# A change to a kernel

A Trainium2 kernel in raw Bass. Each change is traced through the code before it is run; then its result is given, and at the end why.

## The inputs

From the reference program:

~~~python
kernel_name = 'mk_flamingo_gated_d2_seqx_r4_af06a6'
~~~

The reference program's inputs, by name, type and shape:

~~~text
x: float32 [2, 1024, 256]
ctx_2048: float32 [2, 77, 512]
mask_BxS2_if0: int32 [2, 77]
g_xattn: float32 [2]
g_ffn: float32 [2]
L0_xattn_W_in: float32 [256, 256]
L0_xattn_b_in: float32 [256]
L0_xattn_g_res: float32 [256]
L0_xattn_g_init: float32 [512]
L0_ffn_Wr: float32 [256, 8]
L0_ffn_br: float32 [8]
L0_ffn_W1: float32 [8, 256, 1024]
L0_ffn_b1: float32 [8, 1024]
L0_ffn_W2: float32 [8, 1024, 256]
L0_ffn_b2: float32 [8, 256]
L1_xattn_w_qkv: float32 [768, 256]
L1_xattn_w_proj: float32 [256, 256]
L1_xattn_b_proj: float32 [256]
L1_ffn_gate_w: float32 [32, 256]
L1_ffn_w1: float32 [32, 256, 192]
L1_ffn_w3: float32 [32, 256, 192]
L1_ffn_w2: float32 [32, 192, 256]
L1_ffn_e_bias: float32 [32]
~~~

## The kernel

This version passes the check below. Parts that the changes do not touch are left out, as marked.

~~~python
from contextlib import ExitStack, contextmanager
import numpy as np
import concourse.bass as bass
from concourse import mybir
F32 = mybir.dt.float32
BF16 = mybir.dt.bfloat16
F16 = mybir.dt.float16
U32 = mybir.dt.uint32
I32 = mybir.dt.int32
ALU = mybir.AluOpType
ACT = mybir.ActivationFunctionType
AX = mybir.AxisListType
P = 128
B, S, D = 2, 1024, 256
DK = D // P
NTOK = B * S
NTILE = NTOK // P
# ... lines 18 to 24 left out
NT1 = (NTOK * K1 - E1) // P + E1
# ... lines 26 to 64 left out
    def __init__(self, eng, sem, carrier=None):
        self.eng, self.sem, self.base, self.k, self.it, self.per, self.carrier = eng, sem, 0, 0, None, 0, carrier
# ... lines 67 to 98 left out
def make_env(nc, ctx, a, out):
# ... lines 100 to 107 left out
    e.sem = new_semaphore
# ... lines 109 to 129 left out
    e.token_u = sb("token_u", [P, NT1 + RING1], U32)
    e.row_u = sb("row_u", [P, NT0], U32)
    e.slot_u = sb("slot_u", [P, NTILE, K1], U32)
    e.gate = sb("gate", [P, NTILE, K1])
# ... lines 134 to 140 left out
    e.ps = ctx.enter_context(nc.psum_tensor("ps", [P, 8, HB], F32))
# ... lines 142 to 144 left out
    e.y = [dram("y0", [NTOK * K0 + P, D]), dram("y1", [NT1 * P, D])]
# ... lines 146 to 169 left out
    e.raw.gate = carve(RAW0 + (6 + DK) * D * 4, [D])
# ... lines 171 to 189 left out
def prepare(e):
    nc, a, ps = e.nc, e.a, e.ps
    sem = e.sem
# ... lines 193 to 213 left out
    earlier = buf([CL])[0:CL]
# ... lines 215 to 236 left out
    with nc.Block() as block:
# ... lines 238 to 304 left out
        def _(act):
            def copies(first, end):
                for n in range(first, end):
                    rows, dst, scale = turn[n][1:]
                    act.wait_ge(tr_raw, n + 1)
                    if scale is None:
                        nc.scalar.activation(dst, ps[:, TRB + n % NTR, 0:rows], ACT.Copy).then_inc(tr_done, 1)
                    else:
                        nc.scalar.activation(dst, ps[:, TRB + n % NTR, 0:rows], ACT.Copy, scale=scale).then_inc(tr_done, 1)
# ... lines 314 to 373 left out
def load_small(e, eng):
    a, raw = e.a, e.raw
    for dst, src in (
# ... lines 377 to 380 left out
        (raw.gate[0:E1, :], a["L1_ffn_gate_w"]),
# ... lines 382 to 392 left out
def later_turns(e):
    turn, raw = [], e.raw
    for dk in range(DK):
# ... lines 396 to 399 left out
        turn.append((raw.gate[0:E1, dk * P:(dk + 1) * P], E1, e.gateT[:, dk, :]))
# ... lines 401 to 415 left out
def mix_and_score(e):
    nc, ps, sem = e.nc, e.ps, e.sem
    xn_ready, xT_raw, xT_ready = sem("mix_xn_ready"), sem("mix_xT_raw"), sem("mix_xT_ready")
# ... lines 419 to 435 left out
    with nc.Block() as block:
# ... lines 437 to 481 left out
        def _(pe):
            for s in range(STEPS_ALL):
                i = s
                if i < NTILE:
                    pe.wait_ge(xn_ready, i + 1)
                    if i >= 2:
                        pe.wait_ge(xT_ready, i - 1)
# ... lines 489 to 492 left out
                if 0 <= j < NTILE:
                    pe.wait_ge(xT_ready, j + 1)
# ... lines 495 to 521 left out
        def _(act):
            for s in range(STEPS_ALL):
                i = s
                if i < NTILE:
                    if i >= U:
                        act.wait_ge(xT_raw, i - U + 1)
                    nc.scalar.activation(xn[:, i % U, :], e.x[:, i, :], ACT.Identity, scale=e.rstd[:, i:i + 1], bias=e.shift[:, i:i + 1]).then_inc(xn_ready, 1)
                j = s - 1
                if 0 <= j < NTILE:
# ... lines 531 to 533 left out
                    nc.scalar.activation(xT[:, j % 2, :, :].rearrange("p k t -> p (k t)"), ps[:, XB + j % 2, 0:D], ACT.Copy).then_inc(xT_ready, 1)
# ... lines 535 to 539 left out
                if 0 <= i < NTILE:
# ... lines 541 to 545 left out
                    nc.scalar.activation(zn[:, i % R, :], e.x[:, i, :], ACT.Identity, scale=e.rstd[:, i:i + 1], bias=e.shift[:, i:i + 1]).then_inc(zn_ready, 1)
                j = s - BEHIND - 1
                if 0 <= j < NTILE:
# ... lines 549 to 551 left out
                    nc.scalar.activation(zT[:, j % 2, :, :].rearrange("p k t -> p (k t)"), ps[:, ZB + j % 2, 0:D], ACT.Copy).then_inc(zT_ready, 1)
def route(e, layer):
    nc, ps, sem = e.nc, e.ps, e.sem
    ne, kk, nt = ((E0, K0, NT0), (E1, K1, NT1))[layer]
# ... lines 556 to 572 left out
    N, NQ = NTILE * ne, NTILE * kk
# ... lines 574 to 578 left out
    chosen = buf([kk, NTILE, ne], BF16)
# ... lines 580 to 585 left out
    slot = buf([NTILE, kk]); slot_i = buf([NTILE, kk]).bitcast(I32)
    part_i = buf([NTILE, kk]).bitcast(I32); part = buf([NTILE, kk]); minus_part = buf([NTILE, kk])
    tile_i = part_i; tile_f = e.tile_f = buf([NTILE, kk])
    row1 = buf([NTILE, kk]); minus_row1 = buf([NTILE, kk])
    choice_rows = NTOK if layer == 0 else 0
    spare = buf([1])
    w = buf([NTILE, kk]); tot = buf([NTILE])
# ... lines 593 to 604 left out
    with nc.Block() as block:
        @block.gpsimd
        def _(pool):
            g_ = nc.gpsimd
            g_.iota(row1, pattern=[[P, NTILE], [choice_rows, kk]], base=1, channel_multiplier=1, allow_small_or_imprecise_dtypes=True)
            g_.iota(minus_row1, pattern=[[-P, NTILE], [-choice_rows, kk]], base=-1, channel_multiplier=-1, allow_small_or_imprecise_dtypes=True)
            g_.iota(spare, pattern=[[0, 1]], base=NTOK * kk + 1, channel_multiplier=1, allow_small_or_imprecise_dtypes=True).then_inc(pool_step, 1)
# ... lines 612 to 618 left out
        def _(act):
# ... lines 620 to 622 left out
            else:
                nc.scalar.activation(sig, e.logits, ACT.Exp, scale=-1.0).then_inc(act_out, 1)
            if layer == 0:
                act.wait_ge(tr_raw, 1)
                nc.scalar.activation(e.b1T, ps[:, TRB, 0:E0 * HK0], ACT.Copy)
# ... lines 628 to 631 left out
            for t in range(TURNS):
# ... lines 633 to 637 left out
                for u in range(WA[t % 2]):
# ... lines 639 to 642 left out
                    nc.scalar.activation(row_is[t % 2][:, u, :], off[t % 2][:, u, :], ACT.Relu, bias=rf[:, q:q + 1], scale=mrf[:, q:q + 1]).then_inc(row_ready, 1)
        @block.vector
        def _(dve):
# ... lines 646 to 659 left out
            if layer == 0:
                ch(v.tensor_tensor(w, top[:, :, 0:kk], bc(top[:, :, 0], kk), ALU.subtract))
                v.engine_nop().then_inc(act_in, 1)
            ch(v.tensor_copy(topf, topi))
            picked = [topf[:, :, k] for k in range(kk)]
            if layer == 1:
                v.tensor_tensor(lows, topf[:, :, 0:kk:2], topf[:, :, 1:kk:2], ALU.min)
                ch(v.tensor_tensor(highs, topf[:, :, 0:kk:2], topf[:, :, 1:kk:2], ALU.max))
# ... lines 668 to 674 left out
            for k in range(kk):
                v.tensor_tensor(chosen[:, k], e.iota[:, 0:ne].unsqueeze(1).broadcast_to([P, NTILE, ne]), bc(picked[k], ne), ALU.is_equal)
            ch(v.memset(tot, 0.0))
            for k in range(1, kk - 1):
                ch(v.tensor_tensor(maskb, maskb if k > 1 else chosen[:, 0], chosen[:, k], ALU.add))
            v.tensor_tensor(maskb, maskb if kk > 2 else chosen[:, 0], chosen[:, kk - 1], ALU.add).then_inc(mask_ready, 1)
            if layer == 0:
# ... lines 682 to 684 left out
                ch(v.scalar_tensor_tensor(e.gate[:, :, 0:kk], w, e.tg[:, 2:3], bc(tot, kk), ALU.mult, ALU.mult))
# ... lines 686 to 698 left out
            for k in range(kk):
# ... lines 700 to 787 left out
def experts0_to_router1(e):
    nc, ps, sem = e.nc, e.ps, e.sem
    gathered = [sem(f"e0_gathered{r}") for r in range(RING0)]
    x_turned, xT_ready = sem("e0_x_turned"), sem("e0_xT_ready")
# ... lines 792 to 796 left out
    ZEROS = NT1 * D // (NT0 - 1)
    assert ZEROS * (NT0 - 1) == NT1 * D
# ... lines 799 to 811 left out
    with nc.Block() as block:
# ... lines 813 to 835 left out
        def _(pe):
# ... lines 837 to 844 left out
            def up(j, r, turn):
                pe.wait_ge(w1_in[r % 2], turn * (RING0 // 2 * 16) + (r // 2 + 1) * 16)
                pe.wait_ge(xT_ready, j + 1)
# ... lines 848 to 857 left out
                    if k == 0:
                        pe.wait_ge(low_ready, j * HALF + HALF)
                    if k == HALF:
                        pe.wait_ge(high_ready, j * HALF + HALF)
                    last = nc.tensor.matmul(ps[:, YB + r % 2, 0:D], hT[:, r % 2, k, :], e.w2[:, ex, k, :], start=(k == 0), stop=(k == HK0 - 1))
                last.then_inc(y_raw, 1)
            def body(j, r, turn, first, last):
                up(j, r, turn)
                if not last:
                    turn_x(j + 1, (r + 1) % RING0, turn + (r + 1) // RING0)
                if not first:
                    down(j - 1, (r - 1) % RING0)
            turn_x(0, 0, 0)
            tile_loop(pe, NT0, RING0, body)
            down(NT0 - 1, (NT0 - 1) % RING0)
            project.tensor(pe)
            attention.tensor(pe)
            output.tensor(pe)
        @block.scalar
        def _(act):
            def copy_x(j, r):
                act.wait_ge(x_turned, j + 1)
                nc.scalar.activation(xT[:, r % 2].rearrange("p k t -> p (k t)"), ps[:, XB, 0:D], ACT.Copy).then_inc(xT_ready, 1)
            def body(j, r, turn, first, last):
                if not last:
                    copy_x(j + 1, (r + 1) % RING0)
                ex = act.value_load(e.expert[0:1, bass.ds(j, 1)], min_val=0, max_val=E0 - 1)
                act.wait_ge(h_raw, j * 2 + 1)
                if at_least(j, 2):
                    act.wait_ge(y_raw, j - 1)
                for k in range(HALF):
                    nc.scalar.activation(hT[:, r % 2, k, :], chunk(r, k), ACT.Relu, bias=e.b1T[:, bass.ds(ex * HK0 + k, 1)]).then_inc(low_ready, 1)
            copy_x(0, 0)
            tile_loop(act, NT0, RING0, body)
            project.scalar(act)
            attention.scalar(act)
            output.scalar(act)
        @block.vector
        def _(dve):
            v = nc.vector
            def out(j, r, turn, fresh):
                ex = dve.value_load(e.expert[0:1, bass.ds(j, 1)], min_val=0, max_val=E0 - 1)
                if not fresh:
                    dve.wait_ge(y_stored, j * 16 - (RING0 - 1) * 16)
                v.tensor_copy(e.rcol[:, r:r + 1], e.row_u[:, bass.ds(j, 1)])
                dve.wait_ge(y_raw, j + 1)
                v.tensor_tensor(e.ysb[:, r, :], ps[:, YB + r % 2, 0:D], e.b2bc[:, ex, :], ALU.add).then_inc(y_ready, 1)
            def next_column(j, r):
                if not isinstance(j, int) or j + RING0 < NT0:
                    dve.wait_ge(x_turned, j + 1)
                    token_column(e, dve, j + RING0, r, tcol_ready)
            def body(j, r, turn, first, last):
                ex = dve.value_load(e.expert[0:1, bass.ds(j, 1)], min_val=0, max_val=E0 - 1)
                dve.wait_ge(h_raw, j * 2 + 2)
                if at_least(j, 2):
                    dve.wait_ge(y_raw, j - 1)
                for k in range(HALF, HK0):
                    v.tensor_scalar(hT[:, r % 2, k, :], chunk(r, k), e.b1T[:, bass.ds(ex * HK0 + k, 1)], 0.0, ALU.add, ALU.max).then_inc(high_ready, 1)
                if not last:
                    next_column(j + 1, (r + 1) % RING0)
                if not first:
                    out(j - 1, (r - 1) % RING0, turn if r else turn - 1, isinstance(j, int) and j <= RING0)
            for j in range(RING0):
                token_column(e, dve, j, j, tcol_ready)
            v.memset(zero, 0.0).then_inc(zero_set, 1)
            next_column(0, 0)
            tile_loop(dve, NT0, RING0, body)
            out(NT0 - 1, (NT0 - 1) % RING0, (NT0 - 1) // RING0, False)
            project.vector(dve)
            attention.vector(dve)
            output.vector(dve)
def experts1(e):
    nc, ps, sem = e.nc, e.ps, e.sem
    kk = K1
    gathered = [sem(f"e1_gathered{r}") for r in range(XRING)]
    w13_in = [sem(f"e1_w13_in{r}") for r in range(RING1)]
    x_turned, xT_ready = sem("e1_x_turned"), sem("e1_xT_ready")
    gu_raw, silu_ready, h_ready = sem("e1_gu_raw"), sem("e1_silu_ready"), sem("e1_h_ready")
    y_raw, y_ready, carrier = sem("e1_y_raw"), sem("e1_y_ready"), sem("e1_carrier")
    y_stored = [sem(f"e1_y_stored{r}") for r in range(RING1)]
# ... lines 938 to 943 stand in the diff
    hT = e.carve(o, [2, 2, P], base=e.scr); o += 2 * 2 * P * 4
    assert o <= E1_SCRATCH
    XB, GB, UB, YB = 0, 2, 4, 6
    LAG_Y = RING1 + 2
    NQ = NTILE * kk
    xg = e.carve(XG_AT, [XRING, D])
    scores = e.carve(YG_AT, [kk, NTILE * E1])
    w = e.carve(YG_AT + kk * NTILE * E1 * 4, [NTILE, kk])
    tot = e.carve(YG_AT + kk * NTILE * E1 * 4 + NQ * 4, [NTILE])
    latest = e.carve(YG_AT + kk * NTILE * E1 * 4 + NQ * 4 + NTILE * 4, [1])[0:NQ]
    rows = [e.carve(at, [D]) for at in range(YG_AT, LOGITS1_AT - D * 4 + 1, D * 4)]
    rows += [e.carve(at, [D], base=e.scr) for at in range(E1_SCRATCH, NTILE * D * 4, D * 4)]
    rows += [e.xg[:, r, :] for r in range(RING1)]
    rows += [e.carve(LOGITS1_AT + n * D * 4, [D]) for n in range(2)]
# ... lines 958 to 963 stand in the diff
        @block.gpsimd
        def _(pool):
            for j in range(NT1):
                n = max(j - XRING + 1, -(-(j - XHEAD) * 2 // 3))
                if n > 0:
                    pool.wait_ge(x_turned, n)
                    pool.sem_inc(carrier, 1)
                pool.indirect_dma_start(out=xg[:, j % XRING, :], out_offset=None, in_=e.xn[1],
                                        in_offset=bass.IndirectOffsetOnAxis(ap=e.token_u[:, j:j + 1], axis=0)).then_inc(gathered[j % XRING], 16)
            pool.wait_ge(need_ready, 1)
            pool.sem_inc(carrier, 1)
            for k in range(kk):
                for i in range(NTILE):
                    if k < kk - 1:
                        q = i * kk + k
                        last_tile = pool.value_load(e.need[0:1, q:q + 1], min_val=RING1 + 1, max_val=NT1 + RING1)
                        pool.wait_ge(y_ready, last_tile)
                        pool.sem_inc(carrier, 1)
                    elif i == 0:
                        pool.wait_ge(y_ready, NT1 + RING1)
                        pool.sem_inc(carrier, 1)
                    pool.indirect_dma_start(out=yg(i, k), out_offset=None, in_=e.y[1],
                                            in_offset=bass.IndirectOffsetOnAxis(ap=e.slot_u[:, i, k:k + 1], axis=0)).then_inc(got[k][i // 2], 16)
        @block.sync
        def _(sp):
            def load(j, r):
                ex = sp.value_load(e.expert[0:1, j:j + 1], min_val=0, max_val=E1 - 1)
                if j >= RING1:
                    sp.wait_ge(gu_raw, (j - RING1) * 2 + 2)
                for at, name in ((0, "L1_ffn_w1"), (I1, "L1_ffn_w3")):
                    sp.dma_start(e.w13[:, r, :, at:at + I1], e.a[name][bass.ds(ex, 1)].rearrange("e (k p) i -> p (e k) i", p=P)).then_inc(w13_in[r], 16)
            def store(j, r):
                sp.wait_ge(y_ready, j + 1)
                sp.dma_start(e.y[1][j * P:(j + 1) * P, :], e.ysb[:, r, :]).then_inc(y_stored[r], 16)
            for j in range(NT1):
                load(j, j % RING1)
                if j >= LAG_Y:
                    store(j - LAG_Y, (j - LAG_Y) % RING1)
            for j in range(NT1 - LAG_Y, NT1):
                store(j, j % RING1)
        @block.tensor
        def _(pe):
            def turn_x(j):
                pe.wait_ge(gathered[j % XRING], j // XRING * 16 + 16)
                for k in range(DK):
                    last = nc.tensor.transpose(ps[:, XB + j % 2, k * P:(k + 1) * P], xg[:, j % XRING, k * P:(k + 1) * P], e.ident[:])
                last.then_inc(x_turned, 1)
            def gate_up(j, r):
                pe.wait_ge(w13_in[r], j // RING1 * 32 + 32)
                pe.wait_ge(xT_ready, j + 1)
                for n in range(3):
                    for k in range(DK):
                        ins = nc.tensor.matmul(chunk(j, n), e.w13[:, r, k, n * P:(n + 1) * P], xT[:, j % 2, k, :], start=(k == 0), stop=(k == DK - 1))
                    if n != 1:
                        ins.then_inc(gu_raw, 1)
            def down(j):
                ex = pe.value_load(e.expert[0:1, j:j + 1], min_val=0, max_val=E1 - 1)
                if j >= 2:
                    pe.wait_ge(y_ready, j - 1)
                pe.wait_ge(h_ready, j + 1)
                for k, n in enumerate((IA, IB_PAD)):
                    last = nc.tensor.matmul(ps[:, YB + j % 2, 0:D], hT[0:n, j % 2, k, :], e.w2b[0:n, ex, k, :], start=(k == 0), stop=(k == 1))
                last.then_inc(y_raw, 1)
            nc.tensor.transpose(ps[0:NQ, YB, 0:P], e.tile_f.rearrange("p i k -> p (i k)"), e.ident[:]).then_inc(need_raw, 1)
            for j in range(2):
                turn_x(j)
            for j in range(NT1):
                if j >= 2:
                    pe.wait_ge(h_ready, j - 1)
                gate_up(j, j % RING1)
                if j == 1:
                    pe.wait_ge(need_max, 1)
                    nc.tensor.transpose(ps[0:1, YB + 1, 0:NQ], latest, e.ident[0:NQ, 0:NQ]).then_inc(need_raw, 1)
                if j == 2:
                    pe.wait_ge(e.w2_in, 32 * (E1 // W2_TURN))
                    pe.wait_ge(need_ready, 1)
                if j >= 2:
                    down(j - 2)
                if j < NT1 - 2:
                    turn_x(j + 2)
            for j in (NT1 - 2, NT1 - 1):
                down(j)
        @block.scalar
        def _(act):
            def copy_x(j):
                act.wait_ge(x_turned, j + 1)
                if j >= 2:
                    act.wait_ge(gu_raw, (j - 2) * 2 + 2)
                nc.scalar.activation(xT[:, j % 2].rearrange("p k t -> p (k t)"), ps[:, XB + j % 2, 0:D], ACT.Copy).then_inc(xT_ready, 1)
            for j in range(2):
                copy_x(j)
            for j in range(NT1):
                if j >= 2:
                    act.wait_ge(h_ready, j - 1)
                act.wait_ge(gu_raw, j * 2 + 1)
                nc.scalar.activation(silu[:, j % 2, 0, :], chunk(j, 0), ACT.Silu).then_inc(silu_ready, 1)
                act.wait_ge(gu_raw, j * 2 + 2)
# ... lines 1061 to 1066 stand in the diff
                act.dma_start(o[:, i, :], e.x[:, i, :]).then_inc(stored, 16)
            act.wait_ge(stored, 16 * NTILE)
        @block.vector
        def _(dve):
            v = nc.vector
            ch = Chain(dve, gate_step)
            def out(j):
                r = j % RING1
                if j >= RING1:
                    dve.wait_ge(y_stored[r], j // RING1 * 16)
                if j >= NT1:
                    v.engine_nop().then_inc(y_ready, 1)
                else:
                    dve.wait_ge(y_raw, j + 1)
                    v.tensor_copy(e.ysb[:, r, :], ps[:, YB + j % 2, 0:D]).then_inc(y_ready, 1)
            v.memset(hT[IB:IB_PAD, :, 1, :], 0.0)
            for k in range(kk):
                ins = v.tensor_tensor(scores[:, k].rearrange("p (i e) -> p i e", e=E1), e.chosen[:, k], e.sig, ALU.mult)
            ch(ins)
            for k in range(kk):
                ins = v.tensor_reduce(w[:, :, k], scores[:, k].rearrange("p (i e) -> p i e", e=E1), AX.X, ALU.add)
            ch(ins)
            ch(v.tensor_reduce(tot, w, AX.X, ALU.add))
            ch(v.reciprocal(tot, tot))
            ch(v.scalar_tensor_tensor(e.gate[:], w, e.tg[:, 3:4], tot.unsqueeze(2).broadcast_to([P, NTILE, kk]), ALU.mult, ALU.mult))
            dve.wait_ge(need_raw, 1)
            v.tensor_reduce(latest, ps[0:NQ, YB, 0:P], AX.X, ALU.max).then_inc(need_max, 1)
            for j in range(NT1):
                if j == 2:
                    dve.wait_ge(need_raw, 2)
                    v.tensor_scalar(e.need[:], ps[0:1, YB + 1, 0:NQ], float(RING1 + 1), None, ALU.add).then_inc(need_ready, 1)
                dve.wait_ge(silu_ready, j * 2 + 2)
                if j >= 2:
                    dve.wait_ge(y_raw, j - 1)
                v.tensor_tensor(hT[0:IB, j % 2, 0, :], chunk(j, 1)[IB:P], silu[0:IB, j % 2, 0, :], ALU.mult)
                v.tensor_tensor(hT[IB:P, j % 2, 0, :], chunk(j, 2)[0:IB], silu[IB:P, j % 2, 0, :], ALU.mult)
                v.tensor_tensor(hT[0:IB, j % 2, 1, :], chunk(j, 2)[IB:P], silu[0:IB, j % 2, 1, :], ALU.mult).then_inc(h_ready, 1)
                if j >= 2:
# ... lines 1105 to 1120 stand in the diff
        def buf(shape, dt=F32):
            got = e.carve(at[0], shape, dt)
            at[0] += int(np.prod(shape)) * (2 if dt in (BF16, F16) else 4)
            assert at[0] <= end, (at[0], end)
            return got
        return buf
    k_at = TOP - GH * (KEYS + 1) * 2
    assert k_at >= e.free0
    q_aug0 = place(e.b2_at, e.wqkv_at)([2, GH, HB], BF16)
    k_aug0 = place(k_at, TOP)([GH, KEYS + 1], BF16)
    v_at = ATT0 + B * MT * D * 4
    e.v_all = place(ATT0, v_at)([B, MT, D])
    buf = place(v_at, e.b2_at)
    e.xn_a = buf([4, D]); e.xT_a = buf([2, DK, HB]); e.parts = [buf([4, 3, HB], BF16), e.carve(0, [4, 3, HB], BF16, base=e.scr)]; e.left = buf([4, HB])
    buf = place(v_at, e.b2_at)
    e.q_aug = [q_aug0, buf([2, GH, HB], BF16)]
    e.k_aug = [k_aug0, buf([GH, KEYS + 1], BF16)]
    prob1 = buf([GH, HB])
    e.v_g = [buf([MT, GH, HD + 1]) for _ in range(2)]
    e.oT = buf([HB])
    buf = place(e.wqkv_at, k_at)
    e.prob = [buf([GH, HB]), prob1]
    e.mx = buf([2 * GH, TPB // 2, 3]).rearrange("p (c h) t k -> p c h t k", c=2); e.row_max = buf([GH, TPB // 2]); e.neg_all = buf([P], BF16); e.rest = buf([GH, TPB // 2]); e.negT = buf([P], BF16)
    e.neg = e.neg_all[:, 0:3 * GH * TPB // 2].rearrange("p (n h t) -> p n h t", n=3, h=GH)
    e.rec = buf([TPB // 2, GH])
    e.sums = buf([TPB // 2, GH, HD + 1])
    e.att = e.carve(0, [NTILE, D], base=e.scr)
def combine_and_project(e, y_ready, y_stored):
    nc, ps, sem, a = e.nc, e.ps, e.sem, e.a
    step, var_ready, std_ready, shift_ready = (sem("qkv_" + n) for n in ("step", "var", "std", "shift"))
    xn_ready, xT_raw, xT_ready, v_raw, v_done = (sem("qkv_" + n) for n in ("xn_ready", "xT_raw", "xT_ready", "v_raw", "v_done"))
    unit_raw, part0, left1, part1, unit_done = (sem("qkv_" + n) for n in ("unit_raw", "part0", "left1", "part1", "unit_done"))
    stored = e.qkv_stored = [[sem(f"qkv_stored{n}_{u}") for u in range(4)] for n in range(2)]
    e.loaded = [sem(f"at_loaded{u}") for u in range(2)]
    e.q2_loaded = [sem(f"at_q2_loaded{u}") for u in range(2)]
    e.unit_done = unit_done
    U = 4
    CH = NTOK // HB
    kp = e.kp.rearrange("c (k p) b t -> k p b c t", p=P)
    SCALE = (float(HD) ** -0.5, 1.0)
    XB, VB, UB = 0, 2, 4
    kk = K0
    got = [sem(f"qkv_got{i}") for i in range(NTILE)]
    summed, added = sem("qkv_summed"), sem("qkv_added")
    yg = e.carve(YG0, [NTILE, kk, D])
    wturn = later_turns(e)
    w_raw, w_done = sem("qkv_w_raw"), sem("qkv_w_done")
    NTR = 4
    def gpsimd(pool):
        def third_parts(c, w):
            for n in range(4):
                pool.wait_ge(part1, (c + 1) * 4 + n + 1)
                nc.gpsimd.tensor_tensor(e.parts[c % 2][:, n, 2, 0:w], e.left[:, n, 0:w], e.parts[c % 2][:, n, 1, 0:w], ALU.subtract).then_inc(unit_done, 1)
        third_parts(-1, CL)
        for c in range(CH):
            third_parts(c, HB)
    def sync(sp):
        sp.wait_ge(y_stored, 16 * NT0)
        y = e.y[0][0:NTOK * kk, :].rearrange("(k i p) d -> p i k d", k=kk, p=P)
        for i in range(NTILE):
            sp.dma_start(yg[:, i, :, :], y[:, i, :, :]).then_inc(got[i], 16)
        for n in range(4):
            sp.wait_ge(unit_done, n + 1)
            sp.dma_start(kp[n % DK, :, n // DK, :, 0:CL], e.parts[1][:, n, :, 0:CL]).then_inc(stored[1][n], 16)
        for c in range(CH - 1):
            store_chunk(e, sp, c)
            if (c + 1) * HB == S:
                for n in range(4):
                    sp.wait_ge(stored[0][n], 16 * (c // 2 + 1))
                    sp.wait_ge(stored[1][n], 16 * (1 + (c + 1) // 2))
                load_group(e, sp, 0, 0)
    def tensor(pe):
        for n, (src, rows, dst) in enumerate(wturn):
            if n >= NTR:
                pe.wait_ge(w_done, n - NTR + 1)
            nc.tensor.transpose(ps[:, XB + n % NTR, 0:rows], src, e.ident[0:rows, 0:rows]).then_inc(w_raw, 1)
        pe.wait_ge(w_done, len(wturn))
        pe.wait_ge(y_ready, NT0)
        for n in range(4):
            nc.tensor.transpose(ps[:, UB + n, 0:CL], e.ctx[:, n // DK, (n % DK) * P:(n % DK + 1) * P], e.ident[0:CL, 0:CL]).then_inc(unit_raw, 1)
        def turn(c):
            for u in range(U):
                i = c * U + u
                pe.wait_ge(xn_ready, i + 1)
                if i >= 2:
                    pe.wait_ge(xT_ready, i - 1)
# ... lines 1207 to 1210 left out
        for c in range(CH):
            for u in range(U):
                i = c * U + u
                pe.wait_ge(xT_ready, i + 1)
# ... lines 1215 to 1226 left out
    def scalar(act):
        for n, (src, rows, dst) in enumerate(wturn):
            act.wait_ge(w_raw, n + 1)
            nc.scalar.activation(dst, ps[:, XB + n % NTR, 0:rows], ACT.Copy).then_inc(w_done, 1)
# ... lines 1231 to 1233 left out
        def norm(c):
            act.wait_ge(shift_ready, c + 1)
            for u in range(U):
# ... lines 1237 to 1239 left out
                nc.scalar.activation(e.xn_a[:, u, :], e.x[:, i, :], ACT.Identity, scale=e.rstd[:, i:i + 1], bias=e.shift[:, i:i + 1]).then_inc(xn_ready, 1)
        def copy(c):
            for u in range(U):
                i = c * U + u
                act.wait_ge(xT_raw, i + 1)
                nc.scalar.activation(e.xT_a[:, c % 2, :, u * P:(u + 1) * P], ps[:, XB + i % 2, 0:D].rearrange("p (k t) -> p k t", k=DK), ACT.Copy).then_inc(xT_ready, 1)
        def first_parts(c, w):
            for n in range(4):
# ... lines 1248 to 1251 left out
                nc.scalar.activation(e.parts[c % 2][:, n, 0, 0:w], ps[:, UB + n, 0:w], ACT.Copy, scale=SCALE[n // DK] if c >= 0 else 1.0).then_inc(part0, 1)
        def second_parts(c, w):
            for n in range(4):
                act.wait_ge(left1, (c + 1) * 4 + n + 1)
                nc.scalar.activation(e.parts[c % 2][:, n, 1, 0:w], e.left[:, n, 0:w], ACT.Copy).then_inc(part1, 1)
# ... lines 1257 to 1270 left out
    def vector(dve):
# ... lines 1272 to 1276 left out
        def combined(c, tiles):
            for i in tiles:
                dve.wait_ge(got[i], 16)
                v.scalar_tensor_tensor(e.x[:, i, :], yg[:, i, 0, :], e.gate[:, i, 0:1], e.x[:, i, :], ALU.mult, ALU.add).then_inc(summed, 1)
            for i in tiles:
                dve.wait_ge(summed, i + 1)
                v.scalar_tensor_tensor(e.x[:, i, :], yg[:, i, 1, :], e.gate[:, i, 1:2], e.x[:, i, :], ALU.mult, ALU.add).then_inc(added, 1)
            for i in tiles:
                dve.wait_ge(added, i + 1)
# ... lines 1286 to 1331 left out
def store_chunk(e, sp, c):
    qp = e.qp.rearrange("c (k p) t -> k p c t", p=P)
    kp = e.kp.rearrange("c (k p) b t -> k p b c t", p=P)
    b, t0 = divmod(c * HB, S)
# ... lines 1336 to 1366 left out
def attend(e, project):
    nc, ps, sem = e.nc, e.ps, e.sem
# ... lines 1369 to 1376 left out
    half_out, half_inverted, half_done = (sem("at_half_" + n) for n in ("out", "inverted", "done"))
# ... lines 1378 to 1507 left out
    def tensor(pe):
# ... lines 1509 to 1513 left out
        def maximum(g, u, c, n, pos, before):
            th, k = divmod(n, 2)
            t, h = divmod(th, GH)
# ... lines 1517 to 1548 left out
        def score(g, u, s, h):
            c, mt = divmod(s, MT)
# ... lines 1551 to 1560 left out
        for pos in range(MAXES + BEFORE):
            c, n = divmod(pos, MAXES)
# ... lines 1563 to 1614 left out
    def scalar(act):
        odds = Odds()
        def out(count):
            act.wait_ge(pv_done, count * MT)
            nc.scalar.activation(e.oT, ps[:, AB, :], ACT.Copy).then_inc(half_out, 1)
        def turned(count):
# ... lines 1621 to 1624 left out
            nc.scalar.activation(e.sums, o[:, :, :, 0:HD + 1], ACT.Copy).then_inc(misc_done, 1)
# ... lines 1626 to 1649 left out
    def vector(dve):
# ... lines 1651 to 1654 left out
        def maximum(c, n, pos, before):
            th, k = divmod(n, 2)
            t, h = divmod(th, GH)
# ... lines 1658 to 1707 left out
        for pos in range(MAXES + BEFORE):
            c, n = divmod(pos, MAXES)
# ... lines 1710 to 1724 left out
def project_and_score(e, attention):
    nc, ps, sem = e.nc, e.ps, e.sem
# ... lines 1727 to 1777 left out
    def scalar(act):
        for s in range(STEPS_ALL):
            j = s - 1
            if 0 <= j < NTILE:
# ... lines 1782 to 1784 left out
                nc.scalar.activation(aT[:, j % 2, :, :].rearrange("p k t -> p (k t)"), ps[:, AB + j % 2, 0:D], ACT.Copy).then_inc(aT_ready, 1)
# ... lines 1786 to 1790 left out
            if 0 <= i < NTILE:
                if i % CHUNK == 0:
                    act.wait_ge(shift_ready, i // CHUNK + 1)
                nc.scalar.activation(zn[:, i, :], e.x[:, i, :], ACT.Identity, scale=e.rstd[:, i:i + 1], bias=e.shift[:, i:i + 1]).then_inc(zn_ready, 1)
            j = s - BEHIND - 1
            if 0 <= j < NTILE:
# ... lines 1797 to 1799 left out
                nc.scalar.activation(zT[:, j % 2, :, :].rearrange("p k t -> p (k t)"), ps[:, ZB + j % 2, 0:D], ACT.Copy).then_inc(zT_ready, 1)
# ... lines 1801 to 1852 left out
~~~

## The check

Each version is built for the chip and then run in the instruction-level simulator with its race detector on. The run must end, and the outputs must be finite and agree with the reference within bounds. A version can fail by a data race, a semaphore race, a deadlock, NaN or inf, wrong values, a read of memory that it has not written, or a refusal by the build. The simulator fills memory that was never written with NaN and refuses most reads of bytes that still belong to an earlier tile. The race detector takes semaphore waits and drains, with what follows from them, as order. Queue order serves between TensorE's matmuls and transposes, except in the row-tile case below; on another engine it does not order a compute instruction's write after an earlier compute instruction's read, whatever the distance. It also counts as data races, when nothing orders them, two engines on one PSUM bank and 32-partition quadrant, reads included; two matmuls from different row tiles of one tiling mode into one bank and quadrant; and two Pool instructions in which different Q7 cores both read or both write the same 16 partitions, the cores being counted from each operand's start partition. A wait on an engine's compute instruction covers its earlier compute instructions. Most reads of SBUF or PSUM bytes last written under another tensor's name are refused, padding included.

## Change 1, to the kernel above

~~~diff
--- before.py
+++ after.py
@@ -938,6 +938,7 @@
     need_raw, need_max, need_ready = sem("e1_need_raw"), sem("e1_need_max"), sem("e1_need_ready")
     got = [[sem(f"e1_got{k}_{p}") for p in range(NTILE // 2)] for k in range(kk)]
     gate_step, summed, added, stored = sem("e1_gate_step"), sem("e1_summed"), sem("e1_added"), sem("e1_stored")
+    weighed = sem("e1_weighed")
     o = 0
     xT = e.carve(o, [2, DK, P], base=e.scr); o += 2 * DK * P * 4
     silu = e.carve(o, [2, 2, P], base=e.scr); o += 2 * 2 * P * 4
@@ -958,6 +959,10 @@
     assert len(rows) >= NQ, len(rows)
     def yg(i, k):
         return rows[k * NTILE + i]
+    WB = 6
+    NP = NTILE // 2
+    def weighted(m):
+        return ps[:, m % WB, :]
     def chunk(j, n):
         return ps[:, GB + j % 2, 0:P] if n == 0 else ps[:, UB + j % 2, (n - 1) * P:n * P]
     with nc.Block() as block:
@@ -1061,6 +1066,15 @@
                 nc.scalar.activation(silu[0:IB, j % 2, 1, :], chunk(j, 1)[0:IB], ACT.Silu).then_inc(silu_ready, 1)
                 if j < NT1 - 2:
                     copy_x(j + 2)
+            act.wait_ge(xT_ready, NT1)
+            act.wait_ge(h_ready, NT1)
+            for m in range((kk - 1) * NP):
+                k, p = divmod(m, NP)
+                act.wait_ge(got[k][p], 32)
+                if m >= WB:
+                    act.wait_ge(summed, m - WB + 1)
+                for i in (2 * p, 2 * p + 1):
+                    nc.scalar.activation(weighted(m)[:, i % 2 * D:(i % 2 + 1) * D], yg(i, k), ACT.Copy, scale=e.gate[:, i, k:k + 1]).then_inc(weighed, 1)
             o = e.out.rearrange("b (t p) d -> p (b t) d", p=P)
             for i in range(NTILE):
                 act.wait_ge(added, i + 1)
@@ -1105,16 +1119,18 @@
                     out(j - 2)
             for j in range(NT1 - 2, NT1 + RING1):
                 out(j)
-            def add(i, k):
-                done = (k * NTILE + i) - NTILE + 1
+            for m in range((kk - 1) * NP):
+                k, p = divmod(m, NP)
+                pair = e.x[:, 2 * p:2 * p + 2, :].rearrange("p i d -> p (i d)")
                 if k > 0:
-                    dve.wait_ge(summed, done)
-                v.scalar_tensor_tensor(e.x[:, i, :], yg(i, k), e.gate[:, i, k:k + 1], e.x[:, i, :], ALU.mult, ALU.add).then_inc(summed if k < kk - 1 else added, 1)
-            for k in range(kk):
-                for p in range(NTILE // 2):
-                    dve.wait_ge(got[k][p], 32)
-                    add(2 * p, k)
-                    add(2 * p + 1, k)
+                    dve.wait_ge(summed, m - NP + 1)
+                dve.wait_ge(weighed, 2 * m + 2)
+                v.tensor_tensor(pair, weighted(m), pair, ALU.add).then_inc(summed, 1)
+            for p in range(NP):
+                dve.wait_ge(summed, (kk - 2) * NP + p + 1)
+                dve.wait_ge(got[kk - 1][p], 32)
+                for i in (2 * p, 2 * p + 1):
+                    v.scalar_tensor_tensor(e.x[:, i, :], yg(i, kk - 1), e.gate[:, i, kk - 1:kk], e.x[:, i, :], ALU.mult, ALU.add).then_inc(added, 1)
 def attention_buffers(e):
     def place(start, end):
         at = [start]
~~~

### Trace

1. The hunks, in order.
- Hunk 1 adds one semaphore, `weighed`.
- Hunk 2 adds `WB = 6`, `NP = NTILE // 2`, and `weighted(m) = ps[:, m % WB, :]`, a view of PSUM banks 0 to 5.
- Hunk 3 adds two waits on the scalar queue (`xT_ready`, `h_ready`), then a loop over m. It waits on `got[k][p]` and `summed`, reads `yg(i, k)` and `e.gate`, and writes banks 0 to 5, incrementing `weighed`.
- Hunk 4 replaces `add` on the vector queue. Choices 0 to kk-2 become one paired `tensor_tensor` per m from PSUM, incrementing `summed` once. The last choice stays a `scalar_tensor_tensor` per tile, incrementing `added`.

2. Sizes. B*S = 2048, so NTILE = 16, NP = 8, D = 256. HB is 512 if each of the 8 parts is one 2 KiB bank. The value of K1 stands in left-out lines; call it kk and use kk = 4 for numbers, which is consistent with `topf[:, :, 0:kk:2]`. Then m runs 0..23. `weighted(m)` is [P, 512], and `i % 2 * D` gives columns 0:256 for i = 2p and 256:512 for i = 2p+1. Both halves are written before any read, so no unwritten column is reached. `pair` rearranges two adjacent rows of `e.x` into 512 contiguous columns, which matches.

3. Banks 0 and 1: can the new ScalarE write meet an old access? XB = 0; PE transposes into `XB + j % 2` and ScalarE copies out. `copy_x` runs 2 + (NT1-2) = NT1 times, so `act.wait_ge(xT_ready, NT1)` is reachable and means every copy has finished. The last copy itself waited for `x_turned` NT1, the last transpose. No PE write to these banks comes later: `turn_x(j + 2)` stops at j = NT1-3. These two banks are free.

4. Banks 2 to 5: GB = 2, UB = 4, and three engines touch them. PE writes: ScalarE waited for `gu_raw` up to (NT1-1)*2+2, whose increment is on chunk 2's last matmul and covers chunk 1 too. ScalarE's own Silu reads: these need an order before its later writes, since ScalarE's queue does not order a write after a read in this check. VectorE does `dve.wait_ge(silu_ready, j * 2 + 2)`, then its three multiplies, the third with `.then_inc(h_ready, 1)`. ScalarE then has `act.wait_ge(h_ready, NT1)`, which is NT1 increments, one per j. That one wait covers VectorE's reads of chunks 1 and 2 and, through `silu_ready`, ScalarE's own reads. Closed by that line.

5. Banks 6 and 7 remain in use by `down` and `out` while the new loop runs. `m % 6` never reaches them, so no shared bank and quadrant arises. The two `need` transposes also live in YB and YB+1.

6. Reuse of a bank inside the new loop. For m = 6, bank 0: `act.wait_ge(summed, 1)`. `summed` is incremented once per m by VectorE, so 1 means the addition of m = 0 is done. At m = 13, bank 1, the wait is for 8, so m = 7 (bank 1) is done. At m = 23, bank 5, it is 18, so m = 17 (bank 5) is done. The write after write on ScalarE goes through the same chain, because VectorE first waited for `weighed`. While ScalarE fills bank m % 6, VectorE can only be on one of m-5..m-1, all other banks.

7. `weighed` counts: two increments per m, both on ScalarE instructions. The wait `2 * m + 2` is 2 for m = 0, 26 for m = 12, 48 for m = 23. Each is the second half of that m. Only one engine increments, in order, so no semaphore race.

8. Accumulation order in `e.x`. For m = 8 (k = 1, p = 0) the wait is `summed >= 1`, the add of m = 0 on the same pair. For m = 15 it is 8, m = 7. For m = 23 it is 16, m = 15. Last choice: `(kk - 2) * NP + p + 1` is 17 for p = 0, which is m = 16 (k = 2, p = 0), and 24 for p = 7, which is m = 23. Every read after write has a real wait. Was `e.x` at k = 0 guarded by something removed? The old `add` waited only when k > 0, so the first round loses nothing, and the block writes `e.x` nowhere earlier.

9. `added`: previously incremented once per tile in order i; now p-major with 2p then 2p+1, so again i order. `act.wait_ge(added, i + 1)` for i = 0, 7, 15 names tiles 0, 7, 15. The output DMA of tile i follows its last write.

10. The moved reads on ScalarE. `yg(i, k)` is written by the Pool gathers, with `got[k][i // 2]` taking 16 twice, and the wait is for 32, the full count of both, so partial completion of either cannot pass. The k = kk-1 rows are still read by VectorE behind `got[kk - 1][p]`, 32. `rows` gives each of the NQ pairs its own buffer, so no gather overwrites a row still being read. `e.gate` is written by VectorE in the chained `scalar_tensor_tensor` before the j loop; `h_ready` comes from later VectorE instructions, so ScalarE's wait covers the gate write.

11. Could the new waits form a cycle? ScalarE needs `got[k][p]`; Pool needs `y_ready`, which comes from `out`. `out` needs `y_raw` and `y_stored`, from PE and SP. PE's last `down` needs `h_ready`, and SP needs `y_ready`; neither needs ScalarE beyond the Silu and copies already issued. VectorE finishes all `out` calls, then enters the m loop; ScalarE may run at most six m ahead, then waits for `summed`, which VectorE supplies as soon as `weighed` allows. Both go by m, the same order in which Pool gathers (k outer, i inner). The stores come after the loop on ScalarE, and nothing waits on those stores before it. No cycle.

12. Legality. ScalarE writes fp32 to PSUM with 256 columns in one bank; the source is SBUF fp32 and the scale is a [P, 1] column, which the Trainium skill's ScalarE page allows as a per-partition pointer. `Copy` is used with a `scale` argument in `prepare`, though its kind is left out there. `tensor_tensor` has one PSUM tensor and one SBUF tensor; the PSUM page's limit of one PSUM tensor input holds. All operands start at partition 0.

13. Values: gate*y is rounded once to fp32 and then added to x, in the same k order. No table accuracy matters if Copy is a plain pass, and the difference is fp32 rounding. PSUM `has_written` bits do not matter, as no matmul accumulates onto these banks afterwards in the block.

14. One extra semaphore: the total cannot be formed, since the body of `new_semaphore` and many lists are left out. One more is a small risk.

15. Weighing: no fault was met. The riskiest new access is ScalarE writing banks 2 to 5, just read by VectorE and ScalarE; `act.wait_ge(h_ready, NT1)` closes it, with `act.wait_ge(summed, m - WB + 1)` for the reuse. The residue is the semaphore count and the builder's view of a column scale on Copy. The forecast is that the version passes.

Verdict before the run: it passes the check (chance of passing: 93 in 100).

### Result

The version passed the check. It also gave the right result on a Trainium2 chip.

## Why change 1 passed

A near version failed with a data race:

~~~text
PsumBankConflict: PSUM bank conflict (core 0): DVE READ(ps) and the earlier Activation WRITE(ps) both use PSUM bank 0, partitions 0-31, and nothing orders them: the earlier instruction is Activation instruction #1387 and engine DVE is only synchronized with Activation instructions through #1386.
Prior Instruction I-20205 : ACT Activation out=[dt.float32@ps_set+256:[[4096, 128], [1, 256]]] in=[dt.float32@arena_set+26880:[[40960, 128], [1, 256]], 0, dt.float32@gate_set+4:[[64, 128], [1, 1]], 0] func=ActivationFunctionType.Copy  update:S[e1_weighed]++1
[cut]
~~~

From that version to this one:

~~~diff
--- before.py
+++ after.py
@@ -961,6 +961,7 @@
         return rows[k * NTILE + i]
     WB = 6
-    def weighted(n):
-        return ps[:, n // 2 % WB, n % 2 * D:n % 2 * D + D]
+    NP = NTILE // 2
+    def weighted(m):
+        return ps[:, m % WB, :]
     def chunk(j, n):
         return ps[:, GB + j % 2, 0:P] if n == 0 else ps[:, UB + j % 2, (n - 1) * P:n * P]
@@ -1068,12 +1069,11 @@
             act.wait_ge(xT_ready, NT1)
             act.wait_ge(h_ready, NT1)
-            for k in range(kk - 1):
-                for i in range(NTILE):
-                    n = k * NTILE + i
-                    if i % 2 == 0:
-                        act.wait_ge(got[k][i // 2], 32)
-                    if n >= 2 * WB:
-                        act.wait_ge(summed, n - 2 * WB + 1)
-                    nc.scalar.activation(weighted(n), yg(i, k), ACT.Copy, scale=e.gate[:, i, k:k + 1]).then_inc(weighed, 1)
+            for m in range((kk - 1) * NP):
+                k, p = divmod(m, NP)
+                act.wait_ge(got[k][p], 32)
+                if m >= WB:
+                    act.wait_ge(summed, m - WB + 1)
+                for i in (2 * p, 2 * p + 1):
+                    nc.scalar.activation(weighted(m)[:, i % 2 * D:(i % 2 + 1) * D], yg(i, k), ACT.Copy, scale=e.gate[:, i, k:k + 1]).then_inc(weighed, 1)
             o = e.out.rearrange("b (t p) d -> p (b t) d", p=P)
             for i in range(NTILE):
@@ -1120,20 +1120,16 @@
             for j in range(NT1 - 2, NT1 + RING1):
                 out(j)
-            def add_weighted(i, k):
-                n = k * NTILE + i
+            for m in range((kk - 1) * NP):
+                k, p = divmod(m, NP)
+                pair = e.x[:, 2 * p:2 * p + 2, :].rearrange("p i d -> p (i d)")
                 if k > 0:
-                    dve.wait_ge(summed, n - NTILE + 1)
-                dve.wait_ge(weighed, n + 1)
-                v.tensor_tensor(e.x[:, i, :], weighted(n), e.x[:, i, :], ALU.add).then_inc(summed, 1)
-            def add_last(i, k):
-                dve.wait_ge(summed, k * NTILE + i - NTILE + 1)
-                v.scalar_tensor_tensor(e.x[:, i, :], yg(i, k), e.gate[:, i, k:k + 1], e.x[:, i, :], ALU.mult, ALU.add).then_inc(added, 1)
-            for k in range(kk - 1):
-                for i in range(NTILE):
-                    add_weighted(i, k)
-            for p in range(NTILE // 2):
+                    dve.wait_ge(summed, m - NP + 1)
+                dve.wait_ge(weighed, 2 * m + 2)
+                v.tensor_tensor(pair, weighted(m), pair, ALU.add).then_inc(summed, 1)
+            for p in range(NP):
+                dve.wait_ge(summed, (kk - 2) * NP + p + 1)
                 dve.wait_ge(got[kk - 1][p], 32)
-                add_last(2 * p, kk - 1)
-                add_last(2 * p + 1, kk - 1)
+                for i in (2 * p, 2 * p + 1):
+                    v.scalar_tensor_tensor(e.x[:, i, :], yg(i, kk - 1), e.gate[:, i, kk - 1:kk], e.x[:, i, :], ALU.mult, ALU.add).then_inc(added, 1)
 def attention_buffers(e):
     def place(start, end):
~~~

The easiest place to break is a PSUM bank holding two tiles' products. ScalarE fills columns 0:256 and then 256:512 of bank `m % WB`, and VectorE must stay out until both are done. `dve.wait_ge(weighed, 2 * m + 2)` does that, since `weighed` rises twice per m. Reuse is closed by `act.wait_ge(summed, m - WB + 1)`: `summed` now rises only after the single add that reads the whole bank.

The near version put n = 0 and n = 1 in bank 0 through `n // 2 % WB`, but waited `dve.wait_ge(weighed, n + 1)`. For n = 0 VectorE went ahead after one write. The message names the other one: `ps_set+256` is the second half of bank 0, and `gate_set+4` is tile 1, choice 0 with four gates per tile. VectorE was synchronized through #1386, and the conflicting write is #1387. Disjoint columns do not help. The rule is in the check, the message and the Trainium skill's PSUM page: two engines may not be in one bank and quadrant at once. On a chip that page gives `PSUM_COLLISION` and wrong data; the near version's chip behaviour is not run.

Its reuse wait, `n - 2 * WB + 1`, also let n = 12 start after add 0 alone, while add 1 could still read bank 0 (not run separately).

The trace in hindsight. The forecast was right. Steps 6 and 7 decided it together: reuse waits for the earlier pair's add, and each `weighed` target is the second half of its m. Recounting gives 8 and 18 for m = 13 and 23, and 2, 26 and 48 for `weighed`. Step 15 ranked banks 2 to 5 as riskiest, while the near version failed on the pair in bank 0, a place step 7 had closed. Step 2's kk = 4 and 512-column bank rested on left-out lines; the message supports both, with partition strides of 64 for the gate (16 tiles by 4) and 4096 for `ps` (8 by 512). The result settles the doubts of steps 12 and 14, the column scale on `Copy` and the extra semaphore.

To carry over. When one engine packs several results into a PSUM bank and another consumes them, check that the consumer waits for the last write into that bank, and that the next writer waits for the last read of it. Waits that cover only the columns used leave a bank conflict with the other engine's access to other columns of the same bank and quadrant, when nothing else orders the two.
